# A change to a kernel

A Trainium2 kernel in raw Bass. Each change is traced through the code before it is run; then its result is given, and at the end why.

## The inputs

From the reference program:

~~~python
kernel_name = 'mk_decoder_postln_d1_seqx_r8_83a17e'
~~~

The reference program's inputs, by name, type and shape:

~~~text
x: float32 [16, 128, 128]
ctx_1024: float32 [16, 128, 128]
L0_attn_Wq: float32 [128, 128]
L0_attn_Wk: float32 [128, 128]
L0_attn_Wv: float32 [128, 128]
L0_attn_Wb: float32 [128, 4]
L0_attn_wq_conv: float32 [128, 4]
L0_attn_wk_conv: float32 [128, 4]
L0_attn_wv_conv: float32 [128, 4]
L0_attn_fir_long: float32 [4, 32, 64]
L0_attn_fir_short: float32 [4, 32, 5]
L0_attn_Wg1: float32 [144, 128]
L0_attn_bg1: float32 [128]
L0_attn_Wg2: float32 [128, 4]
L0_attn_bg2: float32 [4]
L0_attn_logit_temp: float32 [1]
L0_attn_conv_res_logit: float32 [4]
L0_attn_Wres: float32 [128, 4]
L0_attn_bres: float32 [4]
L0_attn_Wog1: float32 [136, 64]
L0_attn_bog1: float32 [64]
L0_attn_Wog2: float32 [64, 1]
L0_attn_bog2: float32 [1]
L0_attn_norm_w: float32 [32]
L0_attn_Wo: float32 [128, 128]
L0_xattn_Wq: float32 [128, 128]
L0_xattn_Wk: float32 [128, 128]
L0_xattn_Wv: float32 [128, 128]
L0_ffn_Wg: float32 [128, 8]
L0_ffn_W1: float32 [8, 128, 256]
L0_ffn_b1: float32 [8, 256]
L0_ffn_W2: float32 [8, 256, 128]
L0_ffn_b2: float32 [8, 128]
~~~

## The kernel

This version passes the check below. Parts that the changes do not touch are left out, as marked.

~~~python
from contextlib import ExitStack
import concourse.bass as bass
from concourse import mybir
F32 = mybir.dt.float32
I32 = mybir.dt.int32
ALU = mybir.AluOpType
ACT = mybir.ActivationFunctionType
AX = mybir.AxisListType
B, L, D = 16, 128, 128
H, DH = 4, 32
G = 4
NG = B // G
# ... lines 13 to 18 left out
NQKV = 3 * D
TAPS = 4
# ... lines 21 to 32 left out
RB = {}
_at = 0
for _name, _n in (("gate_bias", 2 * H), ("bg2", 4), ("temp", 1), ("static", H), ("bog2", 1)):
    RB[_name] = (_at, _at + _n)
    _at += _n
RB_N = _at
CB = {}
_at = 0
for _name, _n in (("bg1", 1), ("bog1", 1), ("norm", 1), ("short", SHORT), ("b1", 2 * E)):
# ... lines 42 to 44 left out
def decoder_kernel(nc, x, ctx_in, wbundle, rbundle, cbundle, ws, wog2, taps_long, w1, w2, b2, tables, decay,
                   blocks_dram, inverse_dram, out):
    stack = ExitStack()
    with stack:
# ... lines 49 to 53 left out
        rb = sb("rb", [128, RB_N])
# ... lines 55 to 67 left out
        wtap = sb("wtap", [128, TAPS, NQKV])
        diag_short = sb("diag_short", [128, SHORT, 128])
        wo_n = sb("wo_n", [128, D])
        temp = sb("temp", [128, 8])
        bg2_t = sb("bg2_t", [128, G, 4])
        static_g = sb("static_g", [128, H])
        half_bog2 = sb("half_bog2", [128, 1])
        def w_of(name):
            a, b = WB[name]
            return wb[:, a:b]
        def r_of(name):
            a, b = RB[name]
            return rb[:, a:b]
        def c_of(name, i=0):
            a, _ = CB[name]
            return cb[:, a + i:a + i + 1]
# ... lines 84 to 130 left out
        xa = over3(G, D)
        xt = over3(G, D)
        xa_c = over3(G, L)
        c_g = over3(G, D)
# ... lines 135 to 177 left out
        w_in = sem("w_in")
# ... lines 179 to 185 left out
        xa_in = sem("xa_in")
        xt_in = sem("xt_in")
        ctx_loaded = sem("ctx_loaded")
# ... lines 189 to 191 left out
        act_step = sem("act_step")
        names = ("ident_ready pool_const act_const dve_const "
                 "vrev_ps vrev_kept xt_ps xc_ready proj_ready proj_free silu_ready zsum_ready tanh_ready sq_ready k_ready kb_ready "
                 "vb_ready v_kept q_ps q_c kh_ps kh_cready kb_ps kb_c gram_ps gram_kept "
                 "solved fir_ps fir_c firt_ps fir_kept a_ps r_ready d_ps u_ready o_ps oc_ready ot_ps delta_ready "
# ... lines 197 to 213 left out
        def give_credits(eng, who):
            for n, k in CREDITS[who].items():
                eng.sem_inc(s[n], k)
        settled = {who: sem("settled_" + who) for who in ("act", "dve")}
        def settle(eng, who):
            eng.sem_inc(settled[who], 1)
        block = stack.enter_context(nc.Block())
        EARLY_LOADS, LATE_LOADS = 4, 8
        CW = 16
        CHUNKS = D // CW
        @block.sync
        def _(sp):
            sp.sem_inc(stored, 16)
            def every_partition(source, a, n):
                return bass.AP(tensor=source.tensor, offset=a, ap=[[0, 128], [1, n]])
            sp.dma_start(x_g[:, :, :], x[0:G].rearrange("b t c -> t b c")).then_inc(x_in, 16)
            for dst, source in ((wb[:, :], wbundle),
                                (rb[:, :], every_partition(rbundle, 0, RB_N)),
                                (wtap[:, :, :].rearrange("p t n -> p (t n)"),
                                 every_partition(rbundle, RB_N, TAPS * NQKV)),
                                (cb[:, :], cbundle)):
                sp.dma_start(dst, source).then_inc(w_in, 16)
            for dst, source in ((ws_sb[:, :], ws), (wog2_sb[:, :], wog2),
                                (tab[:, :, :], tables), (decay_sb[:, :], decay), (b2_sb[:, :], b2),
                                (w1_sb[:, :, :], w1.rearrange("e d h -> d e h")),
                                (w2_sb[:, :, 0, :], w2[:, 0:128, :].rearrange("e h d -> h e d")),
                                (w2_sb[:, :, 1, :], w2[:, 128:256, :].rearrange("e h d -> h e d"))):
                sp.dma_start(dst, source).then_inc(w_late, 16)
            with sp.Fori(1, NG) as g:
                sp.wait_ge(s["xt_ps"], g)
                sp.dma_start(x_g[:, :, :], x[bass.ds(g * G, G)].rearrange("b t c -> t b c")).then_inc(x_in, 16)
            for g in range(NG):
                sp.wait_ge(s["gram_kept"], 2 * H * (g + 1) + credit["gram_kept"])
                for n in range(NC):
                    rows = slice(CH * n, CH * n + CH)
                    sp.dma_start(blocks_dram[GP * g:GP * g + GP, n].rearrange("r j i -> j r i"),
                                 as_t[rows, GP * g:GP * g + GP, 0, rows]).then_inc(blocks_out, 16)
            sp.wait_ge(blocks_out, 16 * NG * NC)
            sp.wait_ge(s["v_kept"], NG + credit["v_kept"])
            sp.wait_ge(s["vb_ready"], NG + credit["vb_ready"])
# ... lines 254 to 259 stand in the diff
            sp.wait_ge(inverse_out, 16)
# ... lines 261 to 270 stand in the diff
            def load_x(g):
                sp.wait_ge(s["x1_ready"], g + credit["x1_ready"])
                sp.dma_start(xa, x[bass.ds(g * G, G)].rearrange("b t c -> t b c")).then_inc(xa_in, 16)
            def load_ctx(g):
                sp.wait_ge(s["ct_ps"], g)
                sp.dma_start(c_g, ctx_in[bass.ds(g * G, G)].rearrange("b t c -> t b c")).then_inc(ctx_loaded, 16)
            def store(g):
                sp.wait_ge(s["fin_ready"], g + 1 + credit["fin_ready"])
                sp.dma_start(out[bass.ds(g * G, G)].rearrange("b t c -> t b c"), fin).then_inc(stored, 16)
            load_ctx(1)
            load_xt(1)
            load_x(1)
            with sp.Fori(2, NG) as g:
                load_xt(g)
                load_ctx(g)
                load_x(g)
                store(g - 2)
            store(NG - 2)
            store(NG - 1)
            sp.wait_ge(stored, 16 * (NG + 1))
        @block.gpsimd
        def _(pool):
            give_credits(pool, "pool")
            pool.memset(ident[:, :], 0.0).then_inc(pool_step, 1)
            pool.memset(masks[:, :, :], 1.0).then_inc(pool_step, 1)
            pool.memset(tie[:, :, :, :], 1.0).then_inc(pool_step, 1)
            pool.memset(xc_pad[:, :, :], 0.0).then_inc(pool_step, 1)
            pool.memset(vc_pad[:, :, :], 0.0).then_inc(pool_step, 1)
            pool.memset(kh_c[:, :, :, :], 0.0).then_inc(pool_step, 1)
            pool.memset(inv[:, :, :, :], 0.0).then_inc(pool_step, 1)
            for k, scale in enumerate((1 / D, 1 / (H * DH * DH), 1 / D, 1 / H)):
                pool.memset(stat_scale[:, :].rearrange("p (a k) -> p a k", k=4)[:, :, k], scale).then_inc(pool_step, 1)
            pool.memset(flip[:, :], 0.0).then_inc(pool_step, 1)
            pool.wait_ge(pool_step, 12)
            pool.affine_select(out=flip[:, :], in_=flip[:, :], compare_op=ALU.not_equal, fill=1.0, base=1 - L,
                               pattern=[[1, 128]], channel_multiplier=1).then_inc(pool_step, 1)
            pool.affine_select(out=ident[:, :], in_=ident[:, :], compare_op=ALU.not_equal, fill=1.0, base=0,
                               pattern=[[-1, 128]], channel_multiplier=1).then_inc(s["ident_ready"], 1)
            pool.affine_select(out=masks[:, 0, :], in_=masks[:, 0, :], compare_op=ALU.is_gt, fill=0.0, base=0,
                               pattern=[[1, L]], channel_multiplier=-1).then_inc(s["pool_const"], 1)
            pool.affine_select(out=masks[:, 1, :], in_=masks[:, 1, :], compare_op=ALU.is_ge, fill=0.0, base=0,
# ... lines 312 to 332 left out
        def _(pe):
# ... lines 334 to 344 left out
            def project(g, b):
# ... lines 346 to 348 left out
                for k in range(TAPS):
                    first = PAD - TAPS + 1 + k
                    pe.matmul(pr[:, 0:NQKV], xc_pad[:, b, first:first + L], wtap[:, k, :],
                              start=(k == 0), stop=(k == TAPS - 1))
                pe.matmul(pr[:, NQKV:NQKV + 2 * H], xc_pad[:, b, PAD:PAD + L], w_of("gates"),
# ... lines 354 to 364 left out
                pe.wait_ge(s["vrev_kept"], g + 1)
                transposes(3, kh_g).then_inc(s["kh_ps"], 1)
                pe.wait_ge(s["kb_ready"], g + 1)
                pe.wait_ge(s["q_c"], g + 1)
                transposes(0, kb_g).then_inc(s["kb_ps"], 1)
            def products(g, r):
                pe.wait_ge(s["kb_c"], g + 1 + credit["kb_c"])
                pe.wait_ge(s["kh_cready"], g + 1)
                for h in range(H):
                    pe.wait_ge(s["gram_kept"], g * 2 * H + r * H + h + 1 - H + credit["gram_kept"])
                    for b in (2 * r, 2 * r + 1):
                        last = pe.matmul(ps[4 + h][:, (b % 2) * 2 * L:(b % 2 + 1) * 2 * L], kh_c[:, h, b, :],
                                         kq_c[:, b, :, :].rearrange("p k t -> p (k t)"), start=True, stop=True)
                    last.then_inc(s["gram_ps"], 1)
            def project_step(g, more):
                project(g, 0)
                keys_transposed(g - 1)
                project(g, 1)
                project(g, 2)
                products(g - 1, 0)
                project(g, 3)
                products(g - 1, 1)
                if more:
                    x_transposed(g + 1)
                q_transposed(g, more)
                v_reversed(g)
            x_transposed(0)
            pe.wait_ge(s["dve_const"], 1)
            pe.wait_ge(w_in, 16 * EARLY_LOADS)
            for b in range(G):
                project(0, b)
            x_transposed(1)
            q_transposed(0, True)
            v_reversed(0)
            with pe.Fori(1, NG - 1) as g:
                project_step(g, True)
            project_step(NG - 1, False)
            keys_transposed(NG - 1)
            for r in range(2):
                products(NG - 1, r)
            pe.wait_ge(s["v_kept"], NG + credit["v_kept"])
            pe.wait_ge(s["kb_c"], NG + credit["kb_c"])
            pe.wait_ge(s["proj_free"], B + credit["proj_free"])
            pe.wait_ge(s["kh_cready"], NG)
            for g in range(NG + 1):
                if g < NG:
                    if g >= 2:
                        pe.wait_ge(s["vc_ready"], g - 1)
                    transposes(g % 2, src[:, g * G:g * G + G, 3, :]).then_inc(s["vt_ps"], 1)
                if g:
                    pe.wait_ge(s["vc_ready"], g)
                    if g >= 3:
                        pe.wait_ge(s["short_ready"], g - 2)
                    for b in range(G):
                        for k in range(SHORT):
                            last = pe.matmul(bank(2 + (g - 1) % 2)[:, b, :], v_columns[(g - 1) % 2][:, b, k:k + L],
                                             diag_short[:, k, :], start=(k == 0), stop=(k == SHORT - 1))
                    last.then_inc(s["short_ps"], 1)
            for k in range(CHUNKS + 1):
                if k < CHUNKS:
                    pe.wait_ge(toep_in[k % 2], 16 * (k // 2 + 1))
                    if k < 2:
                        pe.wait_ge(s["vc_ready"], NG)
                    else:
                        pe.wait_ge(s["fir_c"], k - 1)
                    for c in range(CW):
                        last = pe.matmul(ps[k % 2][c % 4 * 32:c % 4 * 32 + B, c // 4 * L:(c // 4 + 1) * L],
                                         src[:, :, 2, k * CW + c],
                                         toep[:, k % 2, c, :], start=True, stop=True)
                    last.then_inc(s["fir_ps"], 1)
                if k:
                    pe.wait_ge(s["fir_c"], k)
                    if k < 3:
                        pe.wait_ge(s["short_ready"], NG)
                    else:
                        pe.wait_ge(s["fir_kept"], k - 2)
                    transposes(2 + (k - 1) % 2, fir_c[:, (k - 1) % 2, :, :]).then_inc(s["firt_ps"], 1)
            def xat(g):
                pe.wait_ge(xt_in, 16 * (g + 1))
                pe.wait_ge(s["onc_ready"], g + credit["onc_ready"])
                transposes(0, xt).then_inc(s["xat_ps"], 1)
            def source_gate(g):
                pe.wait_ge(s["xac_ready"], g + 1)
                pe.wait_ge(s["x1_ready"], g + credit["x1_ready"])
                pe.matmul(ps[1][:, :], w_of("g1"), xa_c.rearrange("p b t -> p (b t)"), start=True, stop=False)
                pe.wait_ge(s["st_ready"], g + 1)
                transposes(0, st, 32).then_inc(s["st_ps"], 1)
                pe.wait_ge(s["stc_ready"], g + 1)
                pe.matmul(ps[1][:, :], ws_sb[:, 0:D], st_c, start=False, stop=True).then_inc(s["h1_ps"], 1)
            def source_logits(g):
                pe.wait_ge(s["h1_ready"], g + 1)
                for b in range(G):
                    last = pe.matmul(ps[0][:, b * 4:b * 4 + 4], h1[:, b * L:(b + 1) * L], w_of("g2"),
                                     start=True, stop=True)
                last.then_inc(s["logit_ps"], 1)
                pe.matmul(ps[1][0:64, :], w_of("og1"), xa_c.rearrange("p b t -> p (b t)"), start=True, stop=False)
# ... lines 461 to 474 left out
            def wo(g):
                pe.wait_ge(s["onc_ready"], g + 1 + credit["onc_ready"])
                for b in range(G):
                    last = pe.matmul(bank(1)[:, b, :], on_c[:, b, :], wo_n[:, :], start=True, stop=True)
                last.then_inc(s["wo_ps"], 1)
            def ct(g):
                pe.wait_ge(ctx_loaded, 16 * (g + 1))
                pe.wait_ge(s["x2_ready"], g + credit["x2_ready"])
                transposes(2, c_g).then_inc(s["ct_ps"], 1)
            def values(g):
                pe.wait_ge(s["cc_ready"], g + 1)
                for b in range(G):
                    last = pe.matmul(bank(2)[:, b, :], c_c[:, b, :], w_of("xv"), start=True, stop=True)
                last.then_inc(s["vh_ps"], 1)
            def keys(g):
                pe.wait_ge(s["vh_ready"], g + 1)
                pe.wait_ge(s["sum_started"], g + credit["sum_started"])
                pe.matmul(ps[2][:, :], w_of("xk"), c_c.rearrange("p b t -> p (b t)"), start=True, stop=True)
                pe.matmul(ps[3][:, :], w_of("xkr"), c_c.rearrange("p b t -> p (b t)"),
# ... lines 494 to 498 left out
            def queries(g):
                pe.wait_ge(s["x1c_ready"], g + 1)
                pe.matmul(ps[2][:, :], w_of("xq"), x1_c.rearrange("p b t -> p (b t)"), start=True, stop=True)
                pe.matmul(ps[3][:, :], w_of("xqr"), x1_c.rearrange("p b t -> p (b t)"),
# ... lines 503 to 516 left out
            def route(g):
                pe.wait_ge(s["x2c_ready"], g + 1)
                for b in range(G):
                    last = pe.matmul(ps[3][:, b * E:(b + 1) * E], x2_c[:, b, :], w_of("route"), start=True, stop=True)
# ... lines 521 to 543 left out
            pe.wait_ge(s["fir_kept"], CHUNKS)
# ... lines 545 to 628 left out
                hidden(p, 2)
                values(g)
                result(p, 1)
                output_gate(g)
                hidden(p, 3)
                keys(g)
                output_z(g)
                result(p, 2)
                hidden(p, 4)
                result(p, 3)
                ont(g)
                hidden(p, 5)
                wo(g)
                result(p, 4)
                hidden(p, 6)
            step(1, False)
            with pe.Fori(2, NG) as g:
                step(g, True)
            p, q = NG - 1, NG - 2
            x1t(p)
            queries(p)
            result(q, 5)
            hidden(q, 7)
            scores(p)
            result(q, 6)
            attend(p)
            result(q, 7)
            x2t(p)
            route(p)
            hidden(p, 0)
            hidden(p, 1)
            result(p, 0)
            second_biases(p)
            for e in range(2, E):
                hidden(p, e)
                result(p, e - 1)
            result(p, E - 1)
        @block.scalar
        def _(act):
            give_credits(act, "act")
            def toeplitz(k):
# ... lines 670 to 688 stand in the diff
                act.wait_ge(s["proj_ready"], G * g + credit["proj_ready"])
                act.activation(xc_pad[:, :, PAD:], bank(0), ACT.Copy).then_inc(s["xc_ready"], 1)
            def activate(g, b):
                act.wait_ge(s["vb_ready"], g + credit["vb_ready"])
                act.wait_ge(s["v_kept"], g + credit["v_kept"])
                act.wait_ge(s["q_ps"], g + credit["q_ps"])
                act.wait_ge(s["proj_ready"], g * G + b + 1 + credit["proj_ready"])
                pr = ps[1 + b % 2]
                act.activation(qkv_g[:, b, :], pr[:, 0:NQKV], ACT.Silu).then_inc(s["silu_ready"], 1)
                act.activation(graw[:, b, :], pr[:, NQKV:NQKV + 2 * H], ACT.Copy).then_inc(s["proj_free"], 1)
            def square_qk(g):
                act.wait_ge(s["silu_ready"], (g + 1) * G)
                act.wait_ge(s["k_ready"], g)
                act.activation(sq_g[:, 0:2 * G, :].rearrange("p (b k) c -> p b (k c)", b=G), qkv_g[:, :, 0:2 * D],
                               ACT.Square).then_inc(s["sq_ready"], 1)
            def gate_tanh(g):
                act.wait_ge(s["zsum_ready"], g + 1)
                act.activation(gtmp[:, :, :], graw[:, :, :], ACT.Tanh, scale=0.5).then_inc(s["tanh_ready"], 1)
            def keep_q_v(g):
                act.wait_ge(s["q_ps"], g + 1 + credit["q_ps"])
                act.wait_ge(s["gram_ps"], g * 2 * H + credit["gram_ps"])
                act.activation(kq_c[:, :, 1, :], bank(0), ACT.Copy).then_inc(s["q_c"], 1)
                act.wait_ge(s["vrev_ps"], g + 1)
                settle(act, "act")
                act.activation(src[:, bass.ds(g * G, G), 2, :], bank(3), ACT.Copy).then_inc(s["vrev_kept"], 1)
            def keep_keys(g):
                act.wait_ge(s["kh_ps"], g + 1 + credit["kh_ps"])
                for h in range(H):
                    rows = slice(DH * h, DH * h + DH)
                    last = act.activation(kh_c[rows, h, :, :], ps[3][rows, :].rearrange("p (b t) -> p b t", b=G),
                                          ACT.Copy)
                last.then_inc(s["kh_cready"], 1)
                act.wait_ge(s["kb_ps"], g + 1 + credit["kb_ps"])
                act.activation(kq_c[:, :, 0, :], bank(0), ACT.Copy).then_inc(s["kb_c"], 1)
            def project_step(g, more):
                activate(g, 0)
                keep_keys(g - 1)
                for b in range(1, G):
                    activate(g, b)
                square_qk(g)
                if more:
                    xc_columns(g + 1)
                gate_tanh(g)
                keep_q_v(g)
# ... lines 733 to 738 stand in the diff
            xc_columns(1)
            gate_tanh(0)
            keep_q_v(0)
            with act.Fori(1, NG - 1) as g:
                project_step(g, True)
            project_step(NG - 1, False)
            keep_keys(NG - 1)
            def x_columns(g):
                act.wait_ge(s["xat_ps"], g + 1)
                act.wait_ge(s["z_ps"], g + credit["z_ps"])
                act.activation(xa_c, bank(0), ACT.Copy).then_inc(s["xac_ready"], 1)
            def source_gate(g):
                act.wait_ge(s["st_ps"], g + 1 + credit["st_ps"])
                act.activation(st_c, ps[0][0:32, :], ACT.Copy).then_inc(s["stc_ready"], 1)
                act.wait_ge(s["h1_ps"], g + 1)
                act.activation(h1, ps[1][:, :], ACT.Gelu, bias=c_of("bg1")).then_inc(s["h1_ready"], 1)
            def source_exp(g):
                act.wait_ge(s["lmax_ready"], g + 1)
                act.activation(pe4, lg, ACT.Exp).then_inc(s["exp_ready"], 1)
            def square_mixture(g):
                act.wait_ge(s["o_ready"], g + 1)
                act.activation(sq_g[:, 0:G, :], o_g, ACT.Square).then_inc(s["osq_ready"], 1)
            def output_gate(g):
                act.wait_ge(s["st2_ps"], g + 1 + credit["st2_ps"])
                act.activation(st2_c, ps[0][0:32, :], ACT.Copy).then_inc(s["st2c_ready"], 1)
                act.wait_ge(s["h2_ps"], g + 1)
                act.activation(h2, ps[1][0:64, :], ACT.Gelu, bias=cb[0:64, CB["bog1"][0]:CB["bog1"][1]]
                               ).then_inc(s["h2_ready"], 1)
            def output_tanh(g):
                act.wait_ge(s["z_ps"], g + 1 + credit["z_ps"])
                act.activation(og, ps[0][:, 0:G], ACT.Tanh, scale=0.5, bias=half_bog2[:, :]).then_inc(s["og_tanh"], 1)
            def on_columns(g):
                act.wait_ge(s["ont_ps"], g + 1)
                act.activation(on_c, bank(0), ACT.Copy).then_inc(s["onc_ready"], 1)
            def ctx_columns(g):
                act.wait_ge(s["ct_ps"], g + 1)
                act.activation(c_c, bank(2), ACT.Copy).then_inc(s["cc_ready"], 1)
            def keep_values(g):
                act.wait_ge(s["vh_ps"], g + 1)
                act.activation(vh, bank(2), ACT.Copy).then_inc(s["vh_ready"], 1)
            def x1_columns(g):
                act.wait_ge(s["x1t_ps"], g + 1)
                act.activation(x1_c, bank(2), ACT.Copy).then_inc(s["x1c_ready"], 1)
            def x2_columns(g):
                act.wait_ge(s["x2t_ps"], g + 1)
                act.activation(x2_c, bank(3), ACT.Copy).then_inc(s["x2c_ready"], 1)
            def route_exp(g):
                act.wait_ge(s["rmax_ready"], g + 1)
                act.activation(score, ex, ACT.Exp).then_inc(s["rexp_ready"], 1)
            def score_columns(g):
                act.wait_ge(s["scoret_ps"], g + 1)
                act.activation(sct, ps[3][0:E, :], ACT.Copy).then_inc(s["scoret_ready"], 1)
            def hidden(g, e):
                for half in range(2):
                    act.wait_ge(s["hid_ps"], g * 2 * E + 2 * e + half + 1)
                    if half == 0:
                        act.wait_ge(s["y_ps"], g * E + e - 1 + credit["y_ps"])
                    act.activation(hid[:, e % 2, half, :], ps[4 + half][:, :], ACT.Relu,
                                   bias=c_of("b1", 2 * e + half)).then_inc(s["hid_ready"], 1)
            act.wait_ge(s["v_kept"], NG + credit["v_kept"])
            act.wait_ge(s["k_ready"], NG)
            act.activation(sq_g[:, :, :], src[:, :, 3, :], ACT.Square).then_inc(s["ssq_ready"], 1)
            for g in range(NG + 1):
                if g < NG:
                    act.wait_ge(s["vt_ps"], g + 1)
                    if g >= 2:
                        act.wait_ge(s["short_ps"], g - 1)
                    act.activation(v_columns[g % 2][:, :, PAD:], bank(g % 2), ACT.Copy).then_inc(s["vc_ready"], 1)
                if g:
                    act.wait_ge(s["short_ps"], g)
                    act.activation(src[:, g * G - G:g * G, 0, :], bank(2 + (g - 1) % 2), ACT.Copy
                                   ).then_inc(s["short_ready"], 1)
            act.wait_ge(s["short_ready"], NG)
            act.wait_ge(s["sums_ready"], 1)
            act.activation(sq_g[:, :, :], src[:, :, 0, :], ACT.Square).then_inc(s["ssq_ready"], 1)
            for k in range(CHUNKS + 1):
                if k < CHUNKS:
                    act.wait_ge(s["fir_ps"], k + 1)
                    if k + 2 < CHUNKS:
                        toeplitz(k + 2)
                    if k >= 2:
                        act.wait_ge(s["firt_ps"], k - 1)
                    act.activation(fir_c[:, k % 2, :, :], bank(k % 2), ACT.Copy).then_inc(s["fir_c"], 1)
                if k:
                    act.wait_ge(s["firt_ps"], k)
                    act.activation(src[:, :, 1, (k - 1) * CW:k * CW].rearrange("p b c -> p c b"),
                                   bank(2 + (k - 1) % 2, CW)[:, :, 0:B], ACT.Copy).then_inc(s["fir_kept"], 1)
# ... lines 826 to 831 stand in the diff
            for n in range(NC):
                rows = slice(CH * n, CH * n + CH)
                for g in range(NG):
                    at = n * NG + g
                    act.wait_ge(s["d_ps"], at + 1)
                    act.activation(u[rows, GP * g:GP * g + GP, :],
                                   ps[6 + at % 2][rows, :].rearrange("p (r d) -> p r d", r=GP), ACT.Copy
                                   ).then_inc(s["u_ready"], 1)
            act.wait_ge(s["sums_ready"], 3)
            for g in range(NG + 1):
                if g < NG:
                    act.wait_ge(s["o_ps"], g + 1)
                    act.activation(o_c[:, g, :, :], bank(4 + g % 2), ACT.Copy).then_inc(s["oc_ready"], 1)
                if not g:
                    continue
                act.wait_ge(s["delta_ready"], g)
                rows = slice(g * G - G, g * G)
                act.activation(sq_g[:, rows, :], src[:, rows, 2, :], ACT.Square).then_inc(s["ssq_ready"], 1)
            source_gate(0)
            source_exp(0)
            square_mixture(0)
            output_gate(0)
            output_tanh(0)
            on_columns(0)
            def step(g, experts_left):
                p, q = g - 1, g - 2
                x1_columns(p)
                x_columns(g)
                source_gate(g)
                if experts_left:
                    hidden(q, 7)
                source_exp(g)
                x2_columns(p)
                route_exp(p)
                square_mixture(g)
                hidden(p, 0)
                hidden(p, 1)
                score_columns(p)
                ctx_columns(g)
                hidden(p, 2)
                keep_values(g)
                output_gate(g)
                hidden(p, 3)
                output_tanh(g)
                hidden(p, 4)
                on_columns(g)
                hidden(p, 5)
                hidden(p, 6)
            step(1, False)
            with act.Fori(2, NG) as g:
                step(g, True)
            p, q = NG - 1, NG - 2
            x1_columns(p)
            hidden(q, 7)
            x2_columns(p)
            route_exp(p)
            hidden(p, 0)
            hidden(p, 1)
            score_columns(p)
            for e in range(2, E):
                hidden(p, e)
        @block.vector
        def _(dve):
            give_credits(dve, "dve")
            base = [0, 0]
            def own(ins):
                base[1] += 1
                ins.then_inc(dve_step, 1)
                dve.wait_ge(dve_step, base[0] + base[1])
            def rsqrt(y, a, n):
                t = nt1[:, 0:n]
                own(dve.tensor_scalar(y.bitcast(I32), a.bitcast(I32), -0.5, RSQRT_GUESS, ALU.mult, ALU.add))
                for i in range(3):
                    own(dve.tensor_tensor(out=t, in0=y, in1=y, op=ALU.mult))
                    own(dve.scalar_tensor_tensor(out=t, in0=t, scalar=-0.5, in1=a, op0=ALU.mult, op1=ALU.mult))
                    own(dve.scalar_tensor_tensor(out=y, in0=t, scalar=1.5, in1=y, op0=ALU.add, op1=ALU.mult))
            def wide(a, m):
                return a.unsqueeze(len(a.shape)).broadcast_to(list(a.shape) + [m])
            def mid(a, m):
                return a.unsqueeze(1).broadcast_to([a.shape[0], m, a.shape[1]])
            dve.wait_ge(w_in, 16 * EARLY_LOADS)
            dve.wait_ge(s["ident_ready"], 1)
            dve.tensor_tensor(out=wtap[:, :, :], in0=mid(w_of("qkv"), TAPS),
                              in1=wtap[:, :, :], op=ALU.mult)
# ... lines 916 to 928 stand in the diff
                dve.wait_ge(s["proj_free"], G * (g + 1) + credit["proj_free"])
                dve.tensor_tensor(out=gtmp[:, :, :], in0=graw[:, :, :], in1=mid(r_of("gate_bias"), G),
                                  op=ALU.add).then_inc(s["zsum_ready"], 1)
            def norms(g):
                seqs = bass.ds(g * G, G)
                dve.wait_ge(s["sq_ready"], g + 1)
                own(dve.tensor_reduce(out=ss_g[:, :, :].rearrange("p b h -> p (b h)"),
                                      in_=sq_g[:, 0:2 * G, :].rearrange("p k (h d) -> p (k h) d", h=H),
                                      axis=AX.X, op=ALU.add))
                own(dve.tensor_scalar(ss_g[:, :, :], ss_g[:, :, :], 1e-6, None, ALU.add))
                rsqrt(rn_g[:, :, :].rearrange("p b h -> p (b h)"), ss_g[:, :, :].rearrange("p b h -> p (b h)"),
                      G * 2 * H)
                dve.wait_ge(s["kh_ps"], g + credit["kh_ps"])
                dve.tensor_tensor(out=kh_g[:, :, :].rearrange("p b (h d) -> p b h d", h=H),
                                  in0=qkv_g[:, :, D:2 * D].rearrange("p b (h d) -> p b h d", h=H),
                                  in1=wide(rn_g[:, :, H:2 * H], DH), op=ALU.mult).then_inc(s["k_ready"], 1)
                dve.wait_ge(s["tanh_ready"], g + 1)
                own(dve.tensor_scalar(gates[:, seqs, :], gtmp[:, :, :], 0.5, 0.5, ALU.mult, ALU.add))
                dve.wait_ge(s["k_ready"], g + 1)
                dve.wait_ge(s["kb_ps"], g + credit["kb_ps"])
                dve.tensor_tensor(out=kb_g[:, :, :].rearrange("p b (h d) -> p b h d", h=H),
                                  in0=kh_g[:, :, :].rearrange("p b (h d) -> p b h d", h=H),
                                  in1=wide(gates[:, seqs, 0:H], DH), op=ALU.mult).then_inc(s["kb_ready"], 1)
                dve.tensor_copy(rq[:, seqs, :], rn_g[:, :, 0:H])
                dve.tensor_tensor(out=vb[:, :, :].rearrange("p (b h) d -> p b h d", h=H)[:, seqs, :, :],
                                  in0=qkv_g[:, :, 2 * D:3 * D].rearrange("p b (h d) -> p b h d", h=H),
                                  in1=wide(gates[:, seqs, 0:H], DH), op=ALU.mult).then_inc(s["vb_ready"], 1)
            def mask_products(g, r):
                rows_of = as_t[:, :, :, :].rearrange("p (b h) k t -> p b h (k t)", h=H)
                for h in range(H):
                    dve.wait_ge(s["gram_ps"], g * 2 * H + r * H + h + 1 + credit["gram_ps"])
                    dve.tensor_tensor(out=rows_of[:, bass.ds(g * G + 2 * r, 2), h, :], in0=bank(4 + h, 2),
                                      in1=mid(masks[:, :, :].rearrange("p k t -> p (k t)"), 2),
                                      op=ALU.mult).then_inc(s["gram_kept"], 1)
            gate_sums(0)
            norms(0)
            PROJ_STEPS = 13
            start = base[1]
            with dve.Fori(1, NG) as g:
                base[0], base[1] = start + (g - 1) * PROJ_STEPS, 0
                mask_products(g - 1, 0)
                gate_sums(g)
# ... lines 971 to 1026 left out
            def source_moments(k):
                head_moments(lambda i: st_all[:, :, 4 * k + i], B)
                own(dve.tensor_tensor(out=st_all[:, :, 4 * k:4 * k + 4], in0=st_all[:, :, 4 * k:4 * k + 4],
                                      in1=mid(stat_scale[:, 0:4], B), op=ALU.mult))
                dve.sem_inc(s["stats_ready"], 1)
            def source_logits(g):
                dve.wait_ge(s["logit_ps"], g + 1)
                own(dve.scalar_tensor_tensor(out=lg, in0=ps[0][:, 0:16].rearrange("p (b k) -> p b k", b=G),
                                             scalar=temp[:, 4:5], in1=bg2_t[:, :, :], op0=ALU.mult, op1=ALU.add))
                own(dve.tensor_reduce(out=red, in_=lg, axis=AX.X, op=ALU.max))
                dve.tensor_tensor(out=lg, in0=lg, in1=wide(red, 4), op=ALU.subtract).then_inc(s["lmax_ready"], 1)
            def source_weights(g):
# ... lines 1039 to 1041 left out
                own(dve.reciprocal(red, red))
# ... lines 1043 to 1045 left out
                own(dve.reciprocal(red, red))
                own(dve.tensor_tensor(out=pw, in0=pw, in1=wide(red, 4), op=ALU.mult))
                own(dve.tensor_tensor(out=w0, in0=gates[:, seqs, H:2 * H], in1=mid(static_g[:, :], G), op=ALU.mult))
# ... lines 1049 to 1062 left out
            def mixture_stats(g):
# ... lines 1064 to 1068 left out
                dve.tensor_tensor(out=st2[:, :, 0:4], in0=st2[:, :, 0:4], in1=mid(stat_scale[:, 0:4], G),
# ... lines 1070 to 1082 left out
            def x1_norm(g):
                dve.wait_ge(s["wo_ps"], g + 1)
                dve.wait_ge(xa_in, 16 * (g + 1))
                own(dve.tensor_tensor(out=y_g, in0=bank(1), in1=xa, op=ALU.add))
                layernorm(y_g, x1, "x1_ready")
            def rotate_keys(g):
                dve.wait_ge(s["k_rot_ps"], g + 1)
                own(dve.tensor_tensor(out=kt, in0=bank(3), in1=mid(tab[:, 3, :], G), op=ALU.mult))
                own(dve.tensor_tensor(out=kr, in0=bank(2), in1=mid(tab[:, 2, :], G), op=ALU.mult))
                dve.tensor_tensor(out=kr, in0=kr, in1=kt, op=ALU.add).then_inc(s["kr_ready"], 1)
            def rotate_queries(g):
                dve.wait_ge(s["qx_ps"], g + 1)
                own(dve.tensor_tensor(out=qt, in0=bank(3), in1=mid(tab[:, 1, :], G), op=ALU.mult))
                own(dve.tensor_tensor(out=qr, in0=bank(2), in1=mid(tab[:, 0, :], G), op=ALU.mult))
                dve.tensor_tensor(out=qr, in0=qr, in1=qt, op=ALU.add).then_inc(s["qr_ready"], 1)
            def decay_scores(g):
                dve.wait_ge(s["sc_ps"], g + 1)
                dve.tensor_tensor(out=sc_t, in0=bank(3), in1=mid(decay_sb[:, :], G), op=ALU.mult
# ... lines 1101 to 1112 left out
            def choose(g):
# ... lines 1114 to 1124 left out
                own(dve.reciprocal(red, red))
                dve.tensor_tensor(out=score, in0=ex, in1=wide(red, E), op=ALU.mult).then_inc(s["score_ready"], 1)
            def start_sum(g):
                dve.wait_ge(s["x2_ready"], g + 1 + credit["x2_ready"])
                dve.wait_ge(s["binit_ps"], g + 1)
                dve.wait_ge(s["fin_ready"], g + credit["fin_ready"])
                own(dve.tensor_tensor(out=acc, in0=bank(3), in1=x2, op=ALU.add))
                dve.sem_inc(s["sum_started"], 1)
                dve.wait_ge(s["score_ready"], g + 1)
            def add(g, e):
                dve.wait_ge(s["y_ps"], g * E + e + 1 + credit["y_ps"])
                for b in range(G):
                    last = dve.scalar_tensor_tensor(out=acc[:, b, :], in0=bank(6 + e % 2)[:, b, :],
                                                    scalar=score[:, b, e:e + 1], in1=acc[:, b, :],
                                                    op0=ALU.mult, op1=ALU.add)
                last.then_inc(s["y_added"], 1)
                dve.wait_ge(s["y_added"], g * E + e + 1 + credit["y_added"])
            def finish(g):
                dve.wait_ge(stored, 16 * (g + 1))
                layernorm(acc, fin, "fin_ready")
            source_sums(3, 0, B, 1)
            dve.sem_inc(s["sums_ready"], 1)
            source_moments(3)
            dve.wait_ge(blocks_in, 16)
            for j in range(CH - 1):
                n = CH - 1 - j
                p = prod[:, 0:2 * (j + 1) * n].rearrange("p (a c i) -> p a c i", a=2, c=j + 1)
                own(dve.tensor_tensor(out=p, in0=blk[:, :, j, j + 1:].unsqueeze(2).broadcast_to([128, 2, j + 1, n]),
                                      in1=wide(inv[:, :, 0:j + 1, j], n), op=ALU.mult))
                own(dve.tensor_tensor(out=inv[:, :, 0:j + 1, j + 1:], in0=inv[:, :, 0:j + 1, j + 1:], in1=p,
                                      op=ALU.subtract))
            dve.sem_inc(s["solved"], 1)
            source_sums(0, 0, B, 2)
            dve.sem_inc(s["sums_ready"], 1)
            source_moments(0)
            source_sums(1, 0, B, 3)
            dve.sem_inc(s["sums_ready"], 1)
            rotate_keys(0)
            for n in range(1, NC):
                rows = slice(CH * n, CH * n + CH)
                for g in range(NG):
                    dve.wait_ge(s["a_ps"], (n - 1) * NG + g + 1)
                    pairs = vb[rows, GP * g:GP * g + GP, :]
                    dve.tensor_tensor(out=pairs, in0=pairs,
# ... lines 1169 to 1174 stand in the diff
                dve.tensor_tensor(out=src[:, g * G:g * G + G, 2, :].rearrange("p b (h d) -> p b h d", h=H),
                                  in0=ps[6 + g % 2][:, :].rearrange("p (b h d) -> p b h d", b=G, h=H),
                                  in1=wide(rq[:, g * G:g * G + G, :], DH), op=ALU.mult
                                  ).then_inc(s["delta_ready"], 1)
                if g:
                    source_sums(2, g * G - G, g * G, 3 + g)
            source_sums(2, B - G, B, 3 + NG)
            source_moments(2)
            dve.wait_ge(pool_step, 15)
            dve.wait_ge(w_late, 16 * LATE_LOADS)
            source_logits(0)
            source_weights(0)
            mixture(0)
            mixture_stats(0)
            gated(0)
            x1_norm(0)
            def step(g, experts_left):
                p, q = g - 1, g - 2
                if experts_left:
                    add(q, 4)
                rotate_queries(p)
                if experts_left:
                    add(q, 5)
                source_logits(g)
                decay_scores(p)
                source_weights(g)
                if experts_left:
                    add(q, 6)
                x2_norm(p)
                if experts_left:
                    add(q, 7)
                mixture(g)
                route_max(p)
                choose(p)
                mixture_stats(g)
                if experts_left:
                    finish(q)
                start_sum(p)
                add(p, 0)
                add(p, 1)
                rotate_keys(g)
# ... lines 1216 to 1242 left out
def xpos_tables():
# ... lines 1244 to 1247 left out
    scale = scale_vec[None, :] ** (pos / np.float32(512.0))[:, None]
# ... lines 1249 to 1252 left out
    for sc in (scale.astype(np.float64), 1.0 / scale.astype(np.float64)):
# ... lines 1254 to 1259 left out
def kernel(**inputs):
# ... lines 1261 to 1271 left out
    rbundle = np.concatenate([np.zeros(H, np.float32), w["bres"], w["bg2"], w["logit_temp"],
                              w["conv_res_logit"], w["bog2"], taps.reshape(-1)])
# ... lines 1274 to 1282 left out
    arrays = {
        "x": a["x"], "ctx_in": a["ctx_1024"], "wbundle": wbundle, "rbundle": rbundle, "cbundle": cbundle, "ws": ws,
# ... lines 1285 to 1296 left out
~~~

## The check

Each version is built for the chip and then run in the instruction-level simulator with its race detector on. The run must end, and the outputs must be finite and agree with the reference within bounds. A version can fail by a data race, a semaphore race, a deadlock, NaN or inf, wrong values, a read of memory that it has not written, or a refusal by the build. The simulator fills memory that was never written with NaN and refuses most reads of bytes that still belong to an earlier tile. The race detector takes semaphore waits and drains, with what follows from them, as order. Queue order serves between TensorE's matmuls and transposes, except in the row-tile case below; on another engine it does not order a compute instruction's write after an earlier compute instruction's read, whatever the distance. It also counts as data races, when nothing orders them, two engines on one PSUM bank and 32-partition quadrant, reads included; two matmuls from different row tiles of one tiling mode into one bank and quadrant; and two Pool instructions in which different Q7 cores both read or both write the same 16 partitions, the cores being counted from each operand's start partition. A wait on an engine's compute instruction covers its earlier compute instructions. Most reads of SBUF or PSUM bytes last written under another tensor's name are refused, padding included.

## Change 1, to the kernel above

~~~diff
--- before.py
+++ after.py
@@ -254,6 +254,10 @@
             sp.dma_start(blk[:, :, :, :].rearrange("p a j i -> p (a j i)"),
                          blocks_dram.rearrange("r n j i -> (r n j i)").rearrange("(p m) -> p m", p=128)
                          ).then_inc(blocks_in, 16)
+            sp.wait_ge(s["fir_ps"], CHUNKS)
+            sp.dma_start(xt, x[0:G].rearrange("b t c -> t b c")).then_inc(xt_in, 16)
+            sp.dma_start(xa, x[0:G].rearrange("b t c -> t b c")).then_inc(xa_in, 16)
+            sp.dma_start(c_g, ctx_in[0:G].rearrange("b t c -> t b c")).then_inc(ctx_loaded, 16)
             sp.wait_ge(s["solved"], 1)
             sp.dma_start(inverse_dram.rearrange("r n j i -> (r n j i)").rearrange("(p m) -> p m", p=128),
                          inv[:, :, :, :].rearrange("p a j i -> p (a j i)")).then_inc(inverse_out, 16)
@@ -261,10 +265,6 @@
             for n in range(NC):
                 rows = slice(CH * n, CH * n + CH)
                 sp.dma_start(inv_t[rows, :, :], inverse_dram[:, n].rearrange("r j i -> j r i")).then_inc(inverse_in, 16)
-            sp.wait_ge(s["fir_ps"], CHUNKS)
-            sp.dma_start(xt, x[0:G].rearrange("b t c -> t b c")).then_inc(xt_in, 16)
-            sp.dma_start(xa, x[0:G].rearrange("b t c -> t b c")).then_inc(xa_in, 16)
-            sp.dma_start(c_g, ctx_in[0:G].rearrange("b t c -> t b c")).then_inc(ctx_loaded, 16)
             def load_xt(g):
                 sp.wait_ge(s["xat_ps"], g)
                 sp.dma_start(xt, x[bass.ds(g * G, G)].rearrange("b t c -> t b c")).then_inc(xt_in, 16)
@@ -670,19 +670,6 @@
                 source = bass.AP(tensor=taps_long.tensor, offset=k * CW * (2 * L - 1),
                                  ap=[[1, 128], [2 * L - 1, CW], [1, L]])
                 act.dma_start(toep[:, k % 2, :, :], source).then_inc(toep_in[k % 2], 16)
-            toeplitz(0)
-            toeplitz(1)
-            act.wait_ge(w_in, 16 * EARLY_LOADS)
-            a0 = RB["temp"][0]
-            act.activation(temp[:, 0:1], rb[:, a0:a0 + 1], ACT.Abs).then_inc(act_step, 1)
-            act.wait_ge(act_step, 1)
-            act.activation(temp[:, 1:2], temp[:, 0:1], ACT.Exp, scale=-1.0).then_inc(act_step, 1)
-            act.wait_ge(act_step, 2)
-            act.activation(temp[:, 2:3], temp[:, 1:2], ACT.Ln, bias=1.0).then_inc(act_step, 1)
-            act.activation(static_g[:, :], r_of("static"), ACT.Tanh, scale=0.5).then_inc(act_step, 1)
-            act.activation(half_bog2[:, :], r_of("bog2"), ACT.Copy, scale=0.5).then_inc(act_step, 1)
-            act.wait_ge(act_step, 5)
-            act.sem_inc(s["act_const"], 1)
             act.wait_ge(pool_step, 13)
             def xc_columns(g):
                 act.wait_ge(s["xt_ps"], g + 1)
@@ -733,6 +720,8 @@
             xc_columns(0)
             for b in range(G):
                 activate(0, b)
+            toeplitz(0)
+            toeplitz(1)
             act.wait_ge(s["silu_ready"], G)
             act.activation(sq_g[:, 0:2 * G, :].rearrange("p (b k) c -> p b (k c)", b=G), qkv_g[:, :, 0:2 * D],
                            ACT.Square).then_inc(s["sq_ready"], 1)
@@ -826,6 +815,16 @@
             ctx_columns(0)
             x_columns(0)
             keep_values(0)
+            a0 = RB["temp"][0]
+            act.activation(temp[:, 0:1], rb[:, a0:a0 + 1], ACT.Abs).then_inc(act_step, 1)
+            act.wait_ge(act_step, 1)
+            act.activation(temp[:, 1:2], temp[:, 0:1], ACT.Exp, scale=-1.0).then_inc(act_step, 1)
+            act.wait_ge(act_step, 2)
+            act.activation(temp[:, 2:3], temp[:, 1:2], ACT.Ln, bias=1.0).then_inc(act_step, 1)
+            act.activation(static_g[:, :], r_of("static"), ACT.Tanh, scale=0.5).then_inc(act_step, 1)
+            act.activation(half_bog2[:, :], r_of("bog2"), ACT.Copy, scale=0.5).then_inc(act_step, 1)
+            act.wait_ge(act_step, 5)
+            act.sem_inc(s["act_const"], 1)
             act.wait_ge(s["fir_kept"], CHUNKS)
             act.wait_ge(s["sums_ready"], 2)
             act.activation(sq_g[:, :, :], src[:, :, 1, :], ACT.Square).then_inc(s["ssq_ready"], 1)
@@ -916,13 +915,6 @@
             for t in range(SHORT):
                 dve.tensor_scalar(diag_short[:, t, :], ident[:, :], c_of("short", t), None, ALU.mult)
             dve.tensor_scalar(wo_n[:, :], w_of("o"), c_of("norm"), None, ALU.mult)
-            dve.wait_ge(s["act_const"], 1)
-            own(dve.tensor_scalar(static_g[:, :], static_g[:, :], 0.5, 0.5, ALU.mult, ALU.add))
-            a0 = RB["temp"][0]
-            own(dve.scalar_tensor_tensor(out=temp[:, 3:4], in0=rb[:, a0:a0 + 1], scalar=0.0, in1=temp[:, 2:3],
-                                         op0=ALU.max, op1=ALU.add))
-            own(dve.reciprocal(temp[:, 4:5], temp[:, 3:4]))
-            own(dve.tensor_scalar(bg2_t[:, :, :], mid(r_of("bg2"), G), temp[:, 4:5], None, ALU.mult))
             dve.sem_inc(s["dve_const"], 1)
             dve.wait_ge(s["pool_const"], 5)
             def gate_sums(g):
@@ -1169,6 +1161,13 @@
                                       in1=ps[4 + ((n - 1) * NG + g) % 2][rows, :].rearrange("p (r d) -> p r d", r=GP),
                                       op=ALU.subtract).then_inc(s["r_ready"], 1)
             source_moments(1)
+            dve.wait_ge(s["act_const"], 1)
+            own(dve.tensor_scalar(static_g[:, :], static_g[:, :], 0.5, 0.5, ALU.mult, ALU.add))
+            a0 = RB["temp"][0]
+            own(dve.scalar_tensor_tensor(out=temp[:, 3:4], in0=rb[:, a0:a0 + 1], scalar=0.0, in1=temp[:, 2:3],
+                                         op0=ALU.max, op1=ALU.add))
+            own(dve.reciprocal(temp[:, 4:5], temp[:, 3:4]))
+            own(dve.tensor_scalar(bg2_t[:, :, :], mid(r_of("bg2"), G), temp[:, 4:5], None, ALU.mult))
             dve.wait_ge(s["fir_ps"], CHUNKS)
             for g in range(NG):
                 dve.wait_ge(s["ot_ps"], g + 1)
~~~

### Trace

1. Hunks in order.
 - Sync: the wait `fir_ps >= CHUNKS` (8) and the loads of `xt`, `xa` and `c_g` (`xt_in`, `xa_in`, `ctx_loaded`) move ahead of the `solved` wait.
 - Sync: the same lines go from after the `inverse_in` loads.
 - Scalar: `toeplitz(0)`, `toeplitz(1)`, the `w_in` wait, the `temp`/`static_g`/`half_bog2` chain and `act_const` leave the start.
 - Scalar: the two toeplitz loads return after `activate(0, b)`.
 - Scalar: the chain returns after `keep_values(0)`, without the `w_in` wait.
 - Vector: the `act_const` wait and four `own` instructions go from before `sem_inc(s["dve_const"], 1)`.
 - Vector: they return after `source_moments(1)`.

2. Sync order. Could waiting for `fir_ps` before `solved` close a cycle? The convolution on PE waits for `toep_in`, `vc_ready`, `fir_c`, `short_ready` and `fir_kept`. Scalar supplies the last four, its printed waits there including `sums_ready >= 1`, which Vector raises before its `blocks_in` wait. The `blocks_in` load is issued before the new wait. None of these needs the inverse, so the queue advances to `solved`.

3. Bytes of the early loads. `xt`, `xa` and `c_g` come from `over3`, whose definition is left out. The kept wait `fir_ps >= 8` covers PE's reads of `toep` and `src`. Whether the bytes also held `prod`, `blk` or `inv`, live until `solved`, cannot be told here, so this stays open and carries no weight.

4. Toeplitz loads. Chunk 0 and 1 now issue after four `activate(0, b)`. PE reads them behind `pe.wait_ge(toep_in[k % 2], 16 * (k // 2 + 1))`, which is 16 for k = 0 and k = 1, then 32 for k = 2. Counts are unchanged and the issue is only later; `activate` does not wait for `toep_in`.

5. Scalar chain without `w_in`. Who orders the `rb` load before `rb[:, a0:a0 + 1]`? Scalar has passed `act.wait_ge(s["proj_ready"], ...)` in `activate`, and PE raises that after `pe.wait_ge(w_in, 16 * EARLY_LOADS)`, 64. Ordering follows transitively. Inside the chain, `act_step` 1, 2 and 5 are still waited for, and `half_bog2` is read later in `output_tanh(0)`.

6. Does the late `act_const` hang Vector? Vector waits for it after the `a_ps` loop; Scalar raises it after `keep_values(0)`, before its waits for `fir_kept` and `sums_ready >= 2`. `keep_values(0)` needs `vh_ps`, hence the ctx load of step 2, which precedes the solve on the sync queue. No circular wait appears. Readers of `temp[:, 4:5]`, `bg2_t` and `static_g` are `source_logits(0)` and `source_weights(0)`, later on Vector, after `own` waits.

7. Counter of `own`. Four fewer increments precede `start = base[1]`, so `start` drops by four along with the real `dve_step`; `PROJ_STEPS = 13` per trip is unaffected. The four return later through the same `base`.

8. What did the removed Vector block wait for? Each `own` does `ins.then_inc(dve_step, 1)` and `dve.wait_ge(dve_step, base[0] + base[1])`. The first such wait covered the earlier un-incremented writes: `wtap`, the `diag_short` scalings and `wo_n`. Now the sequence is `dve.tensor_tensor(out=wtap[:, :, :], ...)`, `diag_short[:, t, :]` writes, `wo_n`, then at once `dve.sem_inc(s["dve_const"], 1)`. None of the three kinds carries an increment and no wait lies between.

9. Is the bare `sem_inc` a completion signal? The Trainium skill's PSUM page says a semaphore op is executed on the sequencer, which waits only for prior instructions to be dispatched; an increment on a trailing sequencer instruction is not completion. So `dve_const` can reach 1 with those writes in flight.

10. Who reads? PE does `pe.wait_ge(s["dve_const"], 1)`, `pe.wait_ge(w_in, 64)`, then `project(0, b)`, whose matmul takes `wtap[:, k, :]` as its moving operand for k = 0..3. `w_in` covers the DMA only. The other printed chain before the first projection, `xc_columns(0)` on Scalar, waits for `xt_ps` and `proj_ready`, neither from Vector. Lines 346 to 348 of `project` are left out, but no printed Vector increment after these writes precedes the projection: the next, `zsum_ready`, follows `proj_free >= 4 + credit["proj_free"]`, which follows the projections. Nothing can order the `wtap` write before the read.

11. Weighing: the unordered Vector write and PE read of `wtap` exists on every schedule and comes first in the run. The simulated data may well be right, but between Vector and PE the detector counts only waits and drains. The possible overlay conflict of step 3 is later and of the same class. Forecast: a data race on `wtap`.

Verdict before the run: it fails with a data race (chance of passing: 4 in 100).

### Result

The version failed with a data race.

~~~text
RaceCondition: Single-core race (core 0)
READ(wtap) without proper synchronization with prior op WRITE(wtap) which is DVE instruction #1, but this READ is only synchronized with DVE instructions through #0.
Prior Instruction I-2768 : DVE TensorTensor wait:S[ident_ready]>=1 out=[dt.float32@wtap_set:[[1536, 128], [1, 1536]]] in=[dt.float32@wb_set:[[1364, 128], [0, 4], [1, 384]], dt.float32@wtap_set:[[1536, 128], [1, 1536]]] op=AluOpType.mult 
Current Instruction I-265 :  PE Matmult wait:S[proj_free]>=1 out=[dt.float32@bank1_set:[[512, 128], [1, 384]]] in=[dt.float32@wtap_set:[[1536, 128], [1, 384]], dt.float32@xc_pad_set+1:[[528, 128], [1, 128]]] start_tensor_calc=True stop_tensor_calc=False tile_size=(128, 128) tile_position=(0, 0) 
~~~

## Trying a fix

Steps 8 to 10 found this fault: DVE instruction #1 is the TensorTensor write of `wtap`, and the PE Matmult I-265 is synchronized only through DVE #0. A repair can wait for completion before `dve_const`; `own` on the last write, `wo_n`, covers `diag_short` too.

~~~diff
--- before.py
+++ after.py
@@ -915,5 +915,5 @@
             for t in range(SHORT):
                 dve.tensor_scalar(diag_short[:, t, :], ident[:, :], c_of("short", t), None, ALU.mult)
-            dve.tensor_scalar(wo_n[:, :], w_of("o"), c_of("norm"), None, ALU.mult)
+            own(dve.tensor_scalar(wo_n[:, :], w_of("o"), c_of("norm"), None, ALU.mult))
             dve.sem_inc(s["dve_const"], 1)
             dve.wait_ge(s["pool_const"], 5)
~~~

The wait on `dve_step` covers `wo_n` and the Vector writes before it, so `dve_const` now follows their completion. The extra increment goes through `base[1]` and so into `start`; `PROJ_STEPS` stays 13. The main risk is the one left open in step 3: `xt`, `xa` and `c_g` may share bytes with data still in use before `solved`, and this race could have hidden that. A pass is likelier than not. Chance of passing: 69 in 100.

The patched version passed the check.

The run confirms the repair in the simulator; the patched version was not run on a chip. It cures the fault, and the early loads and late chain of the change stay. It makes Vector see `wo_n` complete before it goes on, where raising `dve_const` by an increment on that write itself would let it continue. The run settles the risk of step 3 for this version; no run tested those load hunks alone.

## Why change 1 failed

The deciding rule is the check's: it takes waits and drains as order, and a wait on an engine's compute instruction covers its earlier compute instructions. Before the change, the waits inside the four `own` calls supplied that completion ahead of the same bare `sem_inc`.

A chip is exposed too: by the Trainium skill's PSUM page such an increment can fire early, so the matmul may read unscaled taps. Whether the timing exposes it is not run.

The trace in hindsight. Steps 8 to 10 decided it and hold. Recounted: four `own` calls moved, and `dve_const` is raised once, in the failing version as in the patched version. Step 3 rested on left-out `over3` lines and said so; step 10 noted the unseen part of `project`, which the message settles. The passing run closes, in the simulator, the doubts on hangs in steps 2 and 6 and on overlay in step 3, since the repair does not touch those lines. Step 3 is wrong in one detail: `inv` is live beyond `solved`, since the load into `inverse_dram` reads it after that wait, until `inverse_out` reaches 16.

To carry over. When a block is moved out from before a bare `sem_inc`, list the waits that leave with it, and check whether any of them was what made the earlier un-incremented writes complete before the signal.
